# A change to a kernel

A Trainium2 kernel in raw Bass. Each change is traced through the code before it is run; then its result is given, and at the end why.

## The inputs

From the reference program:

~~~python
kernel_name = 'mk_conv_attn_hybrid_d2_conv_nhwc768_r4_7e7bc7'
~~~

The reference program's inputs, by name, type and shape:

~~~text
x: float32 [8, 32, 32, 192]
L0_conv_qkv_w: float32 [192, 576]
L0_conv_qkv_b: float32 [576]
L0_conv_proj_w: float32 [192, 192]
L0_conv_proj_b: float32 [192]
L0_conv_rel_pos_h: float32 [63, 16]
L0_conv_rel_pos_w: float32 [63, 16]
L1_attn_Wq: float32 [192, 192]
L1_attn_bq: float32 [192]
L1_attn_Wk: float32 [192, 192]
L1_attn_bk: float32 [192]
L1_attn_Wv: float32 [192, 192]
L1_attn_bv: float32 [192]
L1_ffn_W1: float32 [16, 192, 192]
L1_ffn_b1: float32 [16, 192]
L1_ffn_W2: float32 [16, 192, 192]
L1_ffn_b2: float32 [16, 192]
L1_ffn_Wg: float32 [16, 192]
L1_ffn_bg: float32 [16]
~~~

## The kernel

This version passes the check below. Parts that the changes do not touch are left out, as marked.

~~~python
from contextlib import ExitStack
import concourse.bass as bass
import numpy as np
from concourse import mybir
F32 = mybir.dt.float32
F16 = mybir.dt.float16
I32 = mybir.dt.int32
ALU = mybir.AluOpType
ACT = mybir.ActivationFunctionType
AX = mybir.AxisListType
P = 128
B, HI, WI, C = 8, 32, 32, 192
L = HI * WI
T = B * L
NH, HD = 12, 16
GH = 4
NG = NH // GH
STEPS = B * NG
CC = C // 2
KT = L // P
QH = L // 512
VW = 2 * HD
REL = HI + WI
PAIR = 2 * L
ROUNDS = T // PAIR
# ... lines 26 to 28 left out
E_N = 16
# ... lines 30 to 34 left out
def attention(nc, name, rel, scale, QK, RL, RLH, VN, OD, onehot_dram, early=None):
# ... lines 36 to 39 left out
    NA = 2 if rel else 1
    MR = 64
    BLK = QH * KT
    UNITS = GH * KT
# ... lines 44 to 48 left out
    with ExitStack() as ctx:
        def sb(n, shape, dt):
            return ctx.enter_context(nc.sbuf_tensor(f"{name}_{n}", shape, dt))
        def sem(n):
            return ctx.enter_context(nc.semaphore(f"{name}_{n}"))
        if rel:
            A = [[sb(f"qrows{i}_{c}", [KR, GH, L], F16) for c in range(NA)] for i in range(2)]
            K = [sb(f"krows{i}", [KR, GH, L], F16) for i in range(2)]
            AM = [[sb(f"qmax{i}_{h}", [P, 2, L], F16) for h in range(2)] for i in range(2)]
            KM = [sb(f"kmax{i}", [P, 2, L], F16) for i in range(2)]
        else:
            A = [[sb(f"qrows{i}", [KR, GH, L], F16)] for i in range(2)]
            K = [sb(f"krows{i}", [KR, GH, L], F16) for i in range(2)]
            AM = [[sb(f"qmax{i}", [P, 2, L], F16)] * 2 for i in range(2)]
            KM = [sb(f"kmax{i}", [P, 2, L], F16) for i in range(2)]
        V = [sb(f"v{i}", [P, KT, GH, VW], F32) for i in range(2)]
        PT = sb("probs", [P, 2, GH, 512], F32)
        MX = [sb(f"halfmax{i}", [P, UNITS, 2], F32) for i in range(2)]
        MC = sb("rowmax", [P, UNITS], F32)
# ... lines 68 to 72 left out
        psS = ctx.enter_context(nc.psum_tensor(f"{name}_psS", [P, 4, 512], F32))
        psR = ctx.enter_context(nc.psum_tensor(f"{name}_psR", [P, 3, 512], F32))
        psO = ctx.enter_context(nc.psum_tensor(f"{name}_psO", [P, 512], F32))
# ... lines 76 to 84 left out
        pvdone = sem("pvdone")
# ... lines 86 to 91 left out
        stored = [sem(f"stored{i}") for i in range(QH)]
# ... lines 93 to 98 left out
        SCORES, PVS, HALFS = 2 * BLK, BLK, QH
# ... lines 100 to 115 left out
        def number(first, last):
            at, out = 0, []
# ... lines 118 to 126 left out
        JOBS_LAST, _ = number(False, True)
# ... lines 128 to 154 left out
        def _(pool):
            def load_terms(s, buf, n):
                at = slice(HD * n, HD * n + HD)
                for c in range(NA):
                    pool.dma_start(A[buf][c][at, :, :], qk(s, TERMS[n][0], 0)).then_inc(loaded[buf], 16)
                pool.dma_start(K[buf][at, :, :], qk(s, TERMS[n][1], 1)).then_inc(loaded[buf], 16)
# ... lines 161 to 173 left out
            def load_max_rel(s, buf, r, half):
                am, at = AM[buf][half], 64 * r
                if half == 1:
                    pool.dma_start(am[at:at + HD, :, :], qk_pair(s, 0, 0, r)).then_inc(loadedm[buf], 16)
# ... lines 178 to 209 left out
            def step(s, u, last):
                for blk in range(BLK):
                    pool.wait_ge(pvdone, s * PVS + blk + 2)
                    nc.gpsimd.sem_inc(paced, 1)
                    if not last:
# ... lines 215 to 221 left out
        def _(sp):
# ... lines 223 to 227 left out
            def rel_rows(s, buf, blk):
                c, kt, qh = blk % 2, blk % KT, blk // KT
                sp.wait_ge(scores, s * SCORES + 2 * (blk - 2) + 2)
                cols = slice(512 * qh, 512 * qh + 512)
                sp.dma_start(A[buf][c][RH:RH + 8, :, cols],
                             RLH[s, kt].rearrange("i (k h) t -> (i k) h t", h=GH)[:, :, cols]).then_inc(relrow[c], 16)
            def store(s, qh, base, n):
                sp.wait_ge(ring_free, base + n + 4)
                sp.dma_start(OD[s][:, 4 * qh:4 * qh + 4, :],
                             OS[:, qh, :, :].rearrange("p (t h) d -> p t (h d)", t=4)).then_inc(stored[qh], 16)
            for qh in range(QH):
                nc.sync.sem_inc(stored[qh], 16)
            def every(rows, n):
                k, t = rows.shape
                return rows.rearrange("k (o t) -> k o t", o=1).to_broadcast([k, n, t])
            for i in range(2 if rel else 0):
                for r in range(2):
                    at = 64 * r + HD
                    sp.dma_start(KM[i][at:at + WI, :, :], every(onehot_dram[HI:REL, :], 2)).then_inc(const_km[i], 16)
                    for half in range(2):
                        cols = slice(512 * half, 512 * half + 512)
                        sp.dma_start(KM[i][at + WI:64 * r + 64, :, cols],
                                     every(onehot_dram[16 * half:16 * half + 16, cols], 2)).then_inc(const_km[i], 16)
            sp.wait_ge(loadedm[0], 16 * NLOADM)
            for i in range(2):
                if rel:
                    kh = bass.AP(onehot_dram.tensor, onehot_dram.offset, [[L, 4], [4 * L + P, KT], [1, P]])
                    for half in range(2):
                        w, h = QR + WI * half, RH + 4 * half
                        sp.dma_start(K[i][w:w + WI, :, :], every(onehot_dram[HI:REL, :], GH)).then_inc(const_dma, 16)
                        for head in range(GH):
                            sp.dma_start(K[i][h:h + 4, head, :].rearrange("k (x t) -> k x t", t=P), kh)\
                              .then_inc(const_dma, 16)
                sp.dma_start(K[i][R:R + 1, :, :], every(onehot_dram[REL:REL + 1, :], GH)).then_inc(const_dma, 16)
            row_of_maxima(0, HALVES + 4)
            def step(i, u, jobs, base, first, last):
                s = 2 * i + u
                more = not (last and u == 1)
                if early is not None and u == 0 and not first:
                    early.tokens(sp, (i - 1) * early.per, ROUNDS * PAIR // P - (ITERS - 2) * early.per if last else early.per)
                for blk in range(BLK):
                    if rel and blk % KT < KT - 2:
                        rel_rows(s, u, blk + 2)
# ... lines 271 to 276 stand in the diff
                        store(s, 0, base, back_number(jobs, u, 0, 0))
                if more:
                    row_of_maxima(1 - u, base + rows_number(jobs, u) + 4)
                else:
                    store(s, 1, base, back_number(jobs, u, 0, 1))
            for u in range(2):
                step(0, u, JOBS_FIRST, BASE0, True, False)
# ... lines 284 to 288 left out
            for qh in range(QH):
                sp.wait_ge(stored[qh], 16 * STEPS + 16)
        @block.tensor
        def _(pe):
            def job(jn, j, base, slot, free, buf, halves, rows):
                pe.wait_ge(ring_free, base + free)
                if j[0] == "max":
                    r, half, p, qt, _ = max_of(j[1])
                    b = (buf + j[2]) % 2
                    at = slice(64 * r, 64 * r + MR)
                    mm = nc.tensor.matmul(psR[:, slot, :], AM[b][half][at, p, P * qt:P * qt + P],
                                          KM[b][at, p, 512 * half:512 * half + 512], start=True, stop=True)
                elif j[0] == "rows":
                    pe.wait_ge(maxed, rows + 1)
                    mm = nc.tensor.transpose(psR[0:UNITS, slot, 0:P], MC[:, :], ident[:, :])
                else:
                    pe.wait_ge(otc, halves + QH * j[1] + j[2] + 2)
                    for qt in range(4):
                        mm = nc.tensor.transpose(psR[:, slot, P * qt:P * qt + P],
                                                 OT[:, j[2], P * qt:P * qt + P], ident[:, :])
                mm.then_inc(ring_full, 1)
            def scores_pair(buf, kt, qh, pair, n, pairs):
                pe.wait_ge(exped, pairs + n + 1)
                for j in range(2):
                    keys, queries = slice(P * kt, P * kt + P), slice(512 * qh, 512 * qh + 512)
                    h = 2 * pair + j
                    mm = nc.tensor.matmul(psS[:, (2 * n + j) % 4, :], K[buf][:, h, keys], A[buf][kt % NA][:, h, queries],
                                          start=True, stop=True)
                mm.then_inc(scores, 1)
            def pv(buf, blk, blks, halves):
                kt, qh = blk % KT, blk // KT
                pe.wait_ge(exped, 2 * (blks + blk + 1) + 2)
                if kt == 0:
                    pe.wait_ge(otc, halves + qh + 1)
                for h in range(GH):
                    mm = nc.tensor.matmul(psO[32 * h:32 * h + 32, :], V[buf][:, kt, h, :], PT[:, blk % 2, h, :],
                                          start=(kt == 0), stop=(kt == KT - 1))
                mm.then_inc(pvdone, 1)
            def step(i, u, jobs, base, first, last, slot, free):
                s = 2 * i + u
                blks, halves = s * BLK, s * QH
                pe.wait_ge(mrow, s * (16 * NROW) + 16 * NROW)
                pe.wait_ge(loaded[u], i * (16 * NLOAD) + 16 * NLOAD)
                for blk in range(BLK):
                    kt, qh = blk % KT, blk // KT
                    if blk == MAXBLK and not last:
                        pe.wait_ge(loadedm[u], i * (16 * NLOADM) + 32 * NLOADM)
                    if rel and kt >= 2:
                        pe.wait_ge(relrow[blk % 2], s * (16 * NREL) + 16 * (3 * qh + kt // 2))
# ... lines 338 to 374 left out
        def _(act):
            nc.scalar.sem_inc(exped, 2)
            nc.scalar.sem_inc(otc, 1)
            def copy_out(s, qh, before):
                act.wait_ge(pvdone, s * PVS + KT * (qh + 1) + 2)
                if before is not None:
                    act.wait_ge(ring_free, before + 4)
                nc.scalar.copy(OT[:, qh, :], psO[:, :]).then_inc(otc, 1)
            def step(i, u, first, last, before):
                s = 2 * i + u
                for n in range(2 * BLK):
                    blk, pair = n // 2, n % 2
                    act.wait_ge(scores, s * SCORES + n + 1)
                    act.wait_ge(pvdone, s * PVS + blk + 1)
# ... lines 389 to 421 left out
        def _(dve):
            nc.vector.sem_inc(pvdone, 2)
            nc.vector.sem_inc(ring_free, 3)
            def job(jn, j, base, slot, buf, steps):
# ... lines 426 to 439 left out
                else:
                    qh, half = j[2], steps * QH + j[1] * QH + j[2]
                    o = psR[:, slot, :].rearrange("p (x v) -> p x v", v=VW)
                    dve.wait_ge(ring_free, base + jn + 3)
                    nc.vector.reciprocal(RC[:, :, :], o[:, :, HD:HD + 1]).then_inc(recips, 1)
                    dve.wait_ge(recips, half + 1)
                    dve.wait_ge(stored[qh], steps * 16 + (16 * j[1] + 16))
                    nc.vector.tensor_tensor(OS[:, qh, :, :], o[:, :, 0:HD], RC[:, :, :].to_broadcast([P, 4 * GH, HD]),
                                            ALU.mult).then_inc(ring_free, 1)
# ... lines 449 to 461 left out
def project(nc, name, first, IN, W, CONST, QK, VN, RL=None, RLH=None, ON=None, X2=None):
    NT = PAIR // P
# ... lines 464 to 466 left out
    with ExitStack() as ctx:
        def sb(n, shape, dt=F32):
            return ctx.enter_context(nc.sbuf_tensor(f"{name}_{n}", shape, dt))
        def ps(n, shape):
            return ctx.enter_context(nc.psum_tensor(f"{name}_{n}", shape, F32))
        def sem(n):
            return ctx.enter_context(nc.semaphore(f"{name}_{n}"))
# ... lines 474 to 477 left out
        WQK = sb("wqk", [CC, 2, 2 * C])
# ... lines 479 to 485 left out
        PROJ = [psV[:, 0, :], psV[:, 1, :], psR[:, 0, :], psR[:, 1, :]]
        wload = sem("wload")
# ... lines 488 to 498 left out
        rsq = sem("rsq")
        gate = sem("gate")
        if first:
            X = sb("xT", [CC, 2, PAIR])
            G = sb("groupmean", [CC, CC])
            ST = sb("stats", [CC, 4, 2, 6])
            MV = sb("meanvar", [CC, 4, 2])
# ... lines 506 to 528 left out
        else:
            O = sb("attn", [P, NT, C])
            X = sb("x", [P, NT, C])
            OTs = sb("attnT", [CC, 2, 2, P])
            XM = sb("xm", [P, NT, C])
            WP = sb("wproj", [CC, 2, C])
            BP = sb("bproj", [P, C])
            ST = sb("stats", [P, NT, 6])
            MV = sb("meanvar", [P, NT, 2])
# ... lines 538 to 542 left out
            oload = sem("oload")
# ... lines 544 to 549 left out
            xm = sem("xm")
# ... lines 551 to 564 left out
        def _(sp):
            for dst, src in ((WQK, W["wqk"].rearrange("(c p) n -> p c n", p=CC)),
                             (WV, W["wv"].rearrange("(c p) n -> p c n", p=CC)),
                             (SC, CONST["sc"])):
                sp.dma_start(dst[:], src).then_inc(wload, 16)
            with nc.allow_non_contiguous_dma(reason="biases, once"):
                sp.dma_start(BQK[:, :], W["bqk"].rearrange("(m p) -> p m", p=P)).then_inc(wload, 16)
            for t in range(2):
                sp.dma_start(BV2[:, C * t:C * t + C], W["bv"].rearrange("(o n) -> o n", o=1).to_broadcast([P, C]))\
                  .then_inc(wload, 16)
            if first:
                sp.dma_start(G[:, :], CONST["group"]).then_inc(wload, 16)
                sp.wait_ge(preset, 3)
                for r in range(2):
                    for h in range(GH):
                        for hw in range(2):
                            row = 64 * r + HD * h
                            with nc.allow_non_contiguous_dma(reason="a small table, once"):
                                sp.dma_start(RT[row:row + HD, hw, :, h], W["relT"][hw]).then_inc(wload, 16)
            else:
                sp.dma_start(WP[:], W["proj_w"].rearrange("(c p) n -> p c n", p=CC)).then_inc(wload, 16)
                sp.dma_start(BP[:, :], W["proj_b"].rearrange("(o n) -> o n", o=1).to_broadcast([P, C]))\
                  .then_inc(wload, 16)
# ... lines 588 to 598 left out
            with sp.Fori(0, ROUNDS) as j:
                if not first:
                    for q in range(4):
# ... lines 602 to 604 left out
                        sp.dma_start(dst, X[:, 4 * q:4 * q + 4, :]).then_inc(x2st, 16)
# ... lines 606 to 611 left out
                for b in range(2):
                    for g in range(NG):
                        sp.dma_start(VN[j * (2 * NG) + (b * NG + g)],
                                     VT[:, b * KT:b * KT + KT, GH * g:GH * g + GH, :]).then_inc(vst, 16)
                if first:
                    for g in range(NG):
                        sp.wait_ge(rlo, j * NR + (2 * NR // NG, NR)[g // 2] + 4)
# ... lines 619 to 629 left out
            sp.wait_ge(qkst, ROUNDS * 192 + 16)
            sp.wait_ge(vst, ROUNDS * 96 + 16)
            if first:
                sp.wait_ge(rst, ROUNDS * 384 + 16)
            else:
                sp.wait_ge(x2st, ROUNDS * 64 + 16)
        @block.gpsimd
        def _(pool):
# ... lines 638 to 642 left out
            pool.wait_ge(wload, NW)
            pool.wait_ge(preset, 3 if first else 2)
            with pool.Fori(0, ROUNDS) as j:
                if first:
# ... lines 647 to 649 left out
                    pool.dma_start(X[:, :, :], src).then_inc(xload, 16)
                    pool.wait_ge(dchain, j * DC + DC)
                    nc.gpsimd.tensor_tensor(RS[:, :], VE[:, :], HALF[:, :], ALU.pow).then_inc(rsq, 1)
                else:
# ... lines 654 to 656 left out
                    for b in range(2):
                        for g in range(NG):
                            pool.dma_start(O[:, KT * b:KT * b + KT, GH * HD * g:GH * HD * g + GH * HD],
                                           ON[j * (2 * NG) + (b * NG + g)])\
                                .then_inc(oload, 16)
# ... lines 662 to 664 left out
                    nc.gpsimd.tensor_tensor(X[:, :, :], X[:, :, :], BP[:, :].rearrange("p (o c) -> p o c", o=1)
                                            .to_broadcast([P, NT, C]), ALU.add).then_inc(xb, 1)
                    for q in range(NT // 4):
                        pool.wait_ge(st, j * (3 * NT // 4) + (3 * q + 3))
                        nc.gpsimd.tensor_tensor(RS[:, 4 * q:4 * q + 4], VE[:, 4 * q:4 * q + 4],
                                                HALF[:, 4 * q:4 * q + 4], ALU.pow).then_inc(rsq, 1)
        @block.tensor
        def _(pe):
            pe.wait_ge(wload, NW)
# ... lines 674 to 680 left out
            def turn_attn(i, j):
                if i == 0:
                    pe.wait_ge(oload, j * 96 + 96)
# ... lines 684 to 686 left out
                for c in range(2):
                    mm = nc.tensor.transpose(psQ[0:CC, i % 2, P * c:P * c + P], O[:, i, CC * c:CC * c + CC], ident[:, :])
                mm.then_inc(otp, 1)
            def proj(i, j):
                pe.wait_ge(ots, j * NT + i + 3)
                pe.wait_ge(x2, j * NT + i + 1)
                for c in range(2):
                    mm = nc.tensor.matmul(PROJ[i % 4][:, 0:C], OTs[:, i % 2, c, :], WP[:, c, :], start=(c == 0), stop=(c == 1))
                mm.then_inc(pps, 1)
            def turn_x(i, j):
                pe.wait_ge(xm, j * NT + i + 1)
                if i >= 2:
                    pe.wait_ge(xnorm, j * NT + i)
                for c in range(2):
                    mm = nc.tensor.transpose(psR[0:CC, 2 + i % 2, P * c:P * c + P], XM[:, i, CC * c:CC * c + CC],
                                             ident[:, :])
                mm.then_inc(xtp, 1)
            def round_of(j, last):
# ... lines 705 to 716 left out
                for m in range(NCH):
                    for q in range(PAIR // 512):
# ... lines 719 to 721 left out
                        for c in range(2):
                            mm = nc.tensor.matmul(psQ[:, n % 2, :], WQK[:, c, P * m:P * m + P],
                                                  XN[:, c, 512 * q:512 * q + 512], start=(c == 0), stop=(c == 1))
                        mm.then_inc(qps, 1)
# ... lines 726 to 729 left out
                for t in range(NT):
# ... lines 731 to 734 left out
                    for c in range(2):
                        mm = nc.tensor.matmul(psV[:, t // 2 % 2, C * (t % 2):C * (t % 2) + C],
                                              XN[:, c, P * t:P * t + P], WV[:, c, :], start=(c == 0), stop=(c == 1))
                    if t % 2 == 1:
                        mm.then_inc(vps, 1)
                if ahead:
                    pe.wait_ge(dchain, (j + 1) * DC + DC)
                if first:
                    for n in range(0, NR, 2):
# ... lines 744 to 751 left out
                        for x in range(RX):
                            for i, (part, of) in enumerate(((0, 0), (0, 1), (1, 0))):
                                for side in range(2):
# ... lines 755 to 765 left out
                                    mm = nc.tensor.matmul(o[:, :, x, :], table.rearrange("p k h -> p (k h)"),
                                                          q[:, :, xx, :] if hw == 0 else q[:, :, :, xx],
                                                          start=(i == 0), stop=(i == 2))
                                    if x == RX - 1 and i == 2:
                                        mm.then_inc(rps, 1)
# ... lines 771 to 777 left out
        def _(act):
            nc.scalar.sem_inc(qf, 2)
            act.wait_ge(wload, NW)
# ... lines 781 to 826 left out
        def _(dve):
# ... lines 828 to 835 left out
            dve.wait_ge(wload, NW)
# ... lines 837 to 841 left out
            def link(j, n, ins):
                ins.then_inc(dchain, 1)
                dve.wait_ge(dchain, j * DC + n)
            def channel_moments(j):
                dve.wait_ge(xload, j * 16 + 16)
                for k in range(4):
                    c, b = k % 2, k // 2
                    for h in range(2):
                        t = b * L + 512 * h
                        ins = nc.vector.bn_stats(ST[:, k, h, :], X[:, c, t:t + 512])
                link(j, 1, ins)
                nc.vector.sem_inc(gate, 1)
                for k in range(4):
                    ins = nc.vector.bn_aggr(MV[:, k, :], ST[:, k, :, :].rearrange("p h s -> p (h s)"))
# ... lines 856 to 865 left out
            def group_norm(j):
                dve.wait_ge(rsq, j + 1)
                dve.wait_ge(vt, j * (NT // 2) + 2)
                for k in range(4):
                    c, b = k % 2, k // 2
                    nc.vector.tensor_scalar(XN[:, c, b * L:b * L + L], X[:, c, b * L:b * L + L], GM[:, k:k + 1],
                                            RS[:, k:k + 1], ALU.subtract, ALU.mult).then_inc(xnorm, 1)
            def residual_and_norm(j):
                dve.wait_ge(xb, j + 1)
                for q in range(NT // 4 + 1):
                    tiles = range(4 * q, 4 * q + 4)
                    at = j * (3 * NT // 4) + 3 * q
                    if q < NT // 4:
                        for t in tiles:
                            dve.wait_ge(pps, j * NT + (t + 1))
                            nc.vector.tensor_tensor(X[:, t, :], PROJ[t % 4][:, 0:C], X[:, t, :], ALU.add).then_inc(x2, 1)
                        dve.wait_ge(x2, j * NT + (4 * q + 4 + 4))
                        for t in tiles:
                            ins = nc.vector.bn_stats(ST[:, t, :], X[:, t, :])
                        ins.then_inc(st, 1)
                        dve.wait_ge(st, at + 1)
                        nc.vector.sem_inc(gate, 1)
                        for t in tiles:
                            ins = nc.vector.bn_aggr(MV[:, t, :], ST[:, t, :])
                        ins.then_inc(st, 1)
                        dve.wait_ge(st, at + 2)
                        nc.vector.tensor_scalar(VE[:, 4 * q:4 * q + 4], MV[:, 4 * q:4 * q + 4, 1], EPS, None, ALU.add)\
                            .then_inc(st, 1)
                    if q > 0:
                        dve.wait_ge(rsq, j * (NT // 4) + q)
                        for t in range(4 * q - 4, 4 * q):
                            nc.vector.tensor_scalar(XM[:, t, :], X[:, t, :], MV[:, t, 0:1], RS[:, t:t + 1],
                                                    ALU.subtract, ALU.mult).then_inc(xm, 1)
            def low_half(j, m, tokens=slice(0, PAIR)):
                dve.wait_ge(hi, j * NCH + m + 1)
                dve.wait_ge(qkst, j * 192 + 16)
                half = nc.vector.scalar_tensor_tensor(HL[1][:, m, tokens], QF[:, m, tokens], SC[:, m:m + 1],
                                                      HL[0][:, m, tokens], ALU.mult, ALU.subtract)
                if tokens.stop != PAIR:
# ... lines 905 to 907 left out
            def round_of(j, last):
                ahead = first and not last
# ... lines 910 to 917 left out
                for n in range(NT // 2):
# ... lines 919 to 923 left out
                    nc.vector.tensor_tensor(
                        VT[:, 2 * n:2 * n + 2, :, 0:HD].rearrange("p t h d -> p (t h) d"),
                        psV[:, n % 2, 0:2 * C].rearrange("p (x d) -> p x d", d=HD),
                        BV2[:, :].rearrange("p (x d) -> p x d", d=HD), ALU.add).then_inc(vt, 1)
                if not first:
                    low_half(j, 1)
                else:
                    for n, (g, hw, x0, _) in enumerate(BANKS):
                        if n % 4 == 3 and n // 4 < PAIR // 512:
                            at = 512 * (n // 4)
                            low_half(j, NCH - 1, slice(at, at + 512))
# ... lines 935 to 937 left out
                        for b in range(2):
                            a = nc.vector.tensor_tensor(dst[b], src[b], high[b], ALU.subtract)
# ... lines 940 to 947 left out
                group_variance(0)
                group_norm(0)
            with dve.Fori(0, ROUNDS - 1) as j:
                round_of(j, False)
            round_of(ROUNDS - 1, True)
CAP = T
NTILE = T // P + E_N
# ... lines 955 to 961 stand in the diff
        def sb(n, shape, dt=F32):
            return ctx.enter_context(nc.sbuf_tensor(f"{name}_{n}", shape, dt))
        def ps(n, shape):
# ... lines 965 to 979 stand in the diff
        OH = sb("chosen", [P, NT, E_N])
        PRE = [sb(f"chosenUpTo{i}", [P, NT, E_N]) for i in range(2)]
        RUN = sb("chosenBefore", [P, E_N])
        DESC = sb("descending", [P, NT, E_N])
        EB = sb("expertBase", [P, NT, E_N])
        PW = sb("place", [P, NT, E_N])
        PO = sb("placeOf", [P, NT, 1])
        POI = sb("placeOfInt", [P, ROUNDS, NT], I32)
        IDF = sb("tokenIds", [P, ROUNDS * NT])
        IDI = sb("tokenIdsInt", [P, ROUNDS * NT], I32)
        TRI = sb("before", [P, P])
        ONE = sb("ones", [P, P])
# ... lines 992 to 998 left out
        GE = sb("past", [P, E_N])
        GEE = sb("pastEnds", [P, E_N])
        JP = sb("tileNumber", [P, 1])
        TL = sb("tileList", [P, 1])
        START = sb("tileStart", [P, 1])
        BASE = sb("tileBase", [P, 1])
        ROW = sb("slotRow", [P, 1], I32)
# ... lines 1006 to 1018 stand in the diff
        ch = sem("ch")
        xtp = sem("xtp")
        xts = sem("xts")
        lg = sem("lg")
        rk = sem("rk")
        scat = sem("scat")
        ids = sem("ids")
        fin = sem("fin")
# ... lines 1027 to 1034 stand in the diff
        block = ctx.enter_context(nc.Block())
        @block.sync
        def _(sp):
            def load_attn(r):
                for b in range(2):
# ... lines 1040 to 1046 stand in the diff
            sp.wait_ge(made, NMADE)
            sp.dma_start(SLOTS.rearrange("(p n) o -> p (n o)", p=P), FILL[:, :]).then_inc(filled, 16)
            for r in range(ROUNDS):
                if r + 2 < ROUNDS:
                    sp.wait_ge(x3, r + 1)
                    load_attn(r + 2)
                sp.wait_ge(nm, r * NM + 3)
                sp.wait_ge(rsq, r + 1)
                sp.dma_start(X3[r * PAIR:r * PAIR + PAIR, :].rearrange("(t p) c -> p t c", p=P), XR[:, tiles(r), :])\
                  .then_inc(x3st, 16)
            sp.wait_ge(x3st, ROUNDS * 16)
        @block.gpsimd
        def _(pool):
            make_identity(nc, pool, ident, made)
            nc.gpsimd.memset(ONE[:, :], 1.0).then_inc(made, 1)
            pool.wait_ge(made, 3)
            nc.gpsimd.affine_select(out=TRI[:, :], in_=ONE[:, :], compare_op=ALU.is_gt, fill=0.0, base=0,
                                    pattern=[[1, P]], channel_multiplier=-1).then_inc(made, 1)
            nc.gpsimd.affine_select(out=UPTO[:, :], in_=ONE[0:E_N, 0:E_N], compare_op=ALU.is_ge, fill=0.0, base=0,
# ... lines 1066 to 1070 left out
            nc.gpsimd.iota(IDF[:, :], [[P, ROUNDS * NT]], base=0, channel_multiplier=1, **exact).then_inc(made, 1)
# ... lines 1072 to 1075 left out
            pool.wait_ge(made, NMADE)
            def root(r):
                pool.wait_ge(nm, r * NM + 4)
                nc.gpsimd.tensor_tensor(XR[:, tiles(r), C + 1:C + 2], VE[:, :, :], HALF[:, :, :], ALU.pow)\
                    .then_inc(rsq, 1)
            def list_tokens(r, t0, t1):
                for t in range(t0, t1):
                    pool.indirect_dma_start(SLOTS, bass.IndirectOffsetOnAxis(ap=POI[:, r, t:t + 1], axis=0),
# ... lines 1084 to 1096 stand in the diff
            pool.indirect_dma_start(SL[:, :], None, SLOTS.rearrange("(r p) o -> r (p o)", p=P),
                                    bass.IndirectOffsetOnAxis(ap=ROW[0:NTILE, 0:1], axis=0)).then_inc(slots, 16)
        @block.tensor
# ... lines 1100 to 1130 stand in the diff
            nc.tensor.matmul(psK[:, 0:E_N], NTB[:, :], UPTO[:, :], start=True, stop=True).then_inc(fin, 1)
            pe.wait_ge(fin, 16)
            nc.tensor.transpose(psC[0:1, 0:P], TL[:, :], ident[:, :]).then_inc(fin, 1)
            pe.wait_ge(fin, 19)
            nc.tensor.transpose(psK[:, 0:NTILE], SLF[:, :], ident[0:NTILE, 0:NTILE]).then_inc(fin, 1)
        @block.scalar
        def _(act):
            for r in range(ROUNDS):
                for n in range(NT // 2):
                    act.wait_ge(xtp, r * (NT // 2) + (n + 1))
                    for t in range(2):
                        a = nc.scalar.copy(XT[:, :, P * (2 * n + t):P * (2 * n + t + 1)],
                                           psT[0:CC, n % 4, 2 * P * t:2 * P * t + 2 * P]
                                           .rearrange("p (c t) -> p c t", c=2))
# ... lines 1145 to 1156 stand in the diff
                    ins = nc.vector.tensor_tensor(x, x, Os[r % 2][:, b].rearrange("p g t c -> p t g c"), ALU.add)
                ins.then_inc(x3, 1)
                dve.wait_ge(x3, r + 1)
                for t in range(NT):
                    ins = nc.vector.bn_stats(ST[:, t, :], X[:, t, 0:C])
                ins.then_inc(nm, 1)
                dve.wait_ge(nm, at + 1)
                for t in range(NT):
# ... lines 1165 to 1188 stand in the diff
                link(nc.vector.tensor_tensor(EQ[:, :, :], EQ[:, :, :], DESC[:, :, :], ALU.mult))
                link(nc.vector.tensor_reduce(LM[:, :, :], EQ[:, :, :], AX.X, ALU.max))
                link(nc.vector.tensor_tensor(OH[:, :, :], DESC[:, :, :], LM[:, :, :].to_broadcast([P, NT, E_N]),
                                             ALU.is_equal))
                link(nc.vector.tensor_copy(PRE[0][:, 0, :], RUN[:, :]))
                link(nc.vector.tensor_copy(PRE[0][:, 1:NT, :], OH[:, 0:NT - 1, :]))
                for k in range(NPRE):
                    old, new, d = PRE[k % 2], PRE[(k + 1) % 2], 1 << k
                    nc.vector.tensor_copy(new[:, 0:d, :], old[:, 0:d, :])
                    link(nc.vector.tensor_tensor(new[:, d:NT, :], old[:, d:NT, :], old[:, 0:NT - d, :], ALU.add))
                link(nc.vector.tensor_tensor(RUN[:, :], PRE[NPRE % 2][:, NT - 1, :], OH[:, NT - 1, :], ALU.add))
                dve.wait_ge(rk, r + 1)
                link(nc.vector.tensor_tensor(PW[:, :, :], psK[:, 0:NT * E_N].rearrange("p (t e) -> p t e", e=E_N),
                                             EB[:, :, :], ALU.add))
                link(nc.vector.tensor_tensor(PW[:, :, :], PW[:, :, :], OH[:, :, :], ALU.mult))
                link(nc.vector.tensor_reduce(PO[:, :, :], PW[:, :, :], AX.X, ALU.add))
# ... lines 1205 to 1213 stand in the diff
                dve.wait_ge(fin, at)
            dve.wait_ge(fin, 1)
            step(2, nc.vector.tensor_scalar(NTi[:, :], psC[0:E_N, 0:1], float(P - 1), None, ALU.add))
            step(3, nc.vector.tensor_scalar(NTi[:, :], NTi[:, :], 7, None, ALU.arith_shift_right))
            step(4, nc.vector.tensor_copy(NTe[:, :], NTi[:, :]))
            step(5, nc.vector.tensor_copy(NTB[:, :], NTe[:, :].to_broadcast([E_N, P])))
            dve.wait_ge(fin, 6)
            step(7, nc.vector.tensor_copy(END[:, :], psK[:, 0:E_N]))
            step(8, nc.vector.tensor_scalar(GE[:, :], END[:, :], JP[:, :], None, ALU.is_le))
            step(9, nc.vector.tensor_tensor(GEE[:, :], GE[:, :], END[:, :], ALU.mult))
            step(10, nc.vector.tensor_reduce(TL[:, :], GE[:, :], AX.X, ALU.add))
            step(11, nc.vector.tensor_reduce(START[:, :], GEE[:, :], AX.X, ALU.max))
            step(12, nc.vector.tensor_tensor(START[:, :], JP[:, :], START[:, :], ALU.subtract))
            step(13, nc.vector.tensor_scalar(BASE[:, :], TL[:, :], float(CAP // P), None, ALU.mult))
            step(14, nc.vector.tensor_tensor(START[:, :], START[:, :], BASE[:, :], ALU.add))
# ... lines 1229 to 1231 left out
            step(18, nc.vector.tensor_copy(TR[:, :], psC[0:1, 0:P]))
# ... lines 1233 to 1235 left out
            step(21, nc.vector.tensor_copy(IXA[:, :], psK[:, 0:NTILE]))
def experts(nc, name, X3, W, wl, WDONE, TLs, IXA, OUT):
# ... lines 1238 to 1241 left out
    with ExitStack() as ctx:
        def sb(n, shape, dt=F32):
            return ctx.enter_context(nc.sbuf_tensor(f"{name}_{n}", shape, dt))
        def ps(n, shape):
            return ctx.enter_context(nc.psum_tensor(f"{name}_{n}", shape, F32))
        def sem(n):
            return ctx.enter_context(nc.semaphore(f"{name}_{n}"))
# ... lines 1249 to 1251 left out
        XM = sb("xm", [P, 2, C])
        XT = sb("xmT", [CC + 1, 2, 2, P])
# ... lines 1254 to 1257 left out
        psX = ps("psX", [P, 2, 512])
        psH = ps("psH", [P, 2, 512])
        psG = ps("psG", [P, 2, 512])
        psY = ps("psY", [P, 2, 512])
# ... lines 1262 to 1266 left out
        xm = sem("xm")
# ... lines 1268 to 1278 left out
        def _(pool):
            make_identity(nc, pool, ident, made)
            pool.wait_ge(made, 2)
            nc.gpsimd.memset(XT[CC:CC + 1], 1.0).then_inc(made, 1)
# ... lines 1283 to 1293 left out
            with pool.Fori(0, NTILE // UN) as i:
                nc.gpsimd.tensor_copy(IX[:, :], IXA[:, bass.ds(i * UN, UN)]).then_inc(ix, 1)
# ... lines 1296 to 1312 left out
        def _(pe):
            pe.wait_ge(made, 5)
            pe.wait_ge(wl, WDONE)
            def turn(dst, src, done):
                for c in range(2):
                    mm = nc.tensor.transpose(dst[0:CC, P * c:P * c + P], src[:, CC * c:CC * c + CC], ident[:, :])
                mm.then_inc(done, 1)
            def layer(dst, xT, w, e, done):
                for c in range(2):
                    k = CC + c
                    mm = nc.tensor.matmul(dst[:, 0:C], xT[0:k, c, :], w[0:k, c, bass.ds(e, 1), :]
                                          .rearrange("p o n -> p (o n)"), start=(c == 0), stop=(c == 1))
                mm.then_inc(done, 1)
            with pe.Fori(0, NTILE // UN) as i:
                ex = [None] * UN
                for k in range(UN + 3):
                    n = i * UN
                    if k < UN:
                        pe.wait_ge(xm, n + (k + 1))
                        pe.wait_ge(xts, n + (k + 1))
                        turn(psX[:, k % 2, :], XM[:, k % 2, :], xtp)
                    if 1 <= k <= UN:
# ... lines 1335 to 1338 left out
                        layer(psH[:, m % 2, :], XT[:, m % 2], WA, ex[m], hp)
# ... lines 1340 to 1350 left out
        def _(act):
# ... lines 1352 to 1357 left out
            with act.Fori(0, NTILE // UN) as i:
                n = i * UN
                for k in range(UN + 2):
                    if k < UN:
                        act.wait_ge(xtp, n + (k + 1 + 2))
                        act.wait_ge(hp, n + (k + 1))
                        to_sbuf(XT[:, k % 2], psX[:, k % 2, :], xts)
# ... lines 1365 to 1374 left out
        def _(dve):
# ... lines 1376 to 1379 left out
            with dve.Fori(0, NTILE // UN) as i:
                n = i * UN
                for k in range(UN + 4):
                    if k < UN:
# ... lines 1384 to 1386 left out
                        nc.vector.tensor_scalar(XM[:, p, :], XG[:, q, 0:C], XG[:, q, C:C + 1], XG[:, q, C + 1:CM],
                                                ALU.subtract, ALU.mult).then_inc(xm, 1)
                    if k >= 4:
                        m = k - 4
                        dve.wait_ge(yp, n + (m + 1 + 2))
                        dve.wait_ge(free, n + (m + 1))
                        nc.vector.tensor_tensor(Y[:, m % NB, :], psY[:, m % 2, 0:C], XG[:, m % NB, 0:C], ALU.add)\
                            .then_inc(ys, 1)
class Early:
    per = 6
    XDONE = 16 * (STEPS // 2 - 1)
    WDONE = 16 * 6
# ... lines 1399 to 1410 stand in the diff
            sp.dma_start(w[0:CC, part], wt.rearrange("(c p) e n -> c p e n", p=CC)[part]).then_inc(self.wl, 16)
        else:
            sp.dma_start(w[CC:CC + 1, 1], bias.rearrange("(o e) n -> o e n", o=1)).then_inc(self.wl, 16)
def hybrid_block(nc, a, out):
    def dram(n, shape, dt=F32):
        return nc.dram_tensor(n, shape, dt, kind=DRAM_KIND).ap()
    QK1 = dram("qk1", (STEPS, 2, 2, GH * HD, L), F16)
    RL1 = dram("rel1", (STEPS, 2, P, L), F16)
    RLH1 = dram("relh1", (STEPS, KT, 2, 4 * GH, L), F16)
    VN1 = dram("v1", (STEPS, P, KT, GH, VW))
    O1 = dram("attn1", (STEPS, P, KT, GH * HD))
    X2 = dram("x2", (T, C))
    QK2 = dram("qk2", (STEPS, 2, 2, GH * HD, L), F16)
    VN2 = dram("v2", (STEPS, P, KT, GH, VW))
    O2 = dram("attn2", (STEPS, P, KT, GH * HD))
    X3 = dram("x3", (T, CM))
    SLOTS = dram("slots", (LIST, 1), I32)
    const = {"group": a["group"], "sc": a["sc1"]}
    project(nc, "p1", True, a["xT"], {"wqk": a["c_wqk"], "bqk": a["c_bqk"], "wv": a["c_wv"], "bv": a["c_bv"],
                                      "relT": a["relT"]}, const, QK1, VN1, RL=RL1, RLH=RLH1)
    attention(nc, "a1", True, 1.0, QK1, RL1, RLH1, VN1, O1, a["onehot"])
    const = {"group": a["group"], "sc": a["sc2"]}
    project(nc, "p2", False, a["x"], {"wqk": a["a_wqk"], "bqk": a["a_bqk"], "wv": a["a_wv"], "bv": a["a_bv"],
                                      "proj_w": a["proj_w"], "proj_b": a["proj_b"]}, const, QK2, VN2, ON=O1, X2=X2)
    with ExitStack() as ctx:
        early = Early(nc, ctx, X2, ((a["w1"], a["b1"]), (a["w2"], a["b2"])))
# ... lines 1437 to 1443 stand in the diff
    t = np.arange(L)
    onehot = np.zeros((REL + 2, L), np.float16)
    onehot[t // WI, t] = 1
    onehot[HI + t % WI, t] = 1
    onehot[REL] = MAXSCALE
    c = np.arange(CC)
    n = C // GROUPS
    group = ((c[:, None] // n == c[None, :] // n) / n).astype(np.float32)
    rows = np.arange(NCH)[None, :] * P + np.arange(P)[:, None]
    sc1 = np.where(rows < C, 1.0, HD ** -0.5).astype(np.float32)
    return {"onehot": onehot, "group": group, "sc1": sc1, "sc2": np.ones((P, NCH), np.float32)}
def kernel(**inputs):
# ... lines 1456 to 1460 left out
    given = {
        "x": x, "xT": x.T,
# ... lines 1463 to 1468 left out
        "wg": i["L1_ffn_Wg"].T, "bg": i["L1_ffn_bg"],
# ... lines 1470 to 1483 left out
~~~

## The check

Each version is built for the chip and then run in the instruction-level simulator with its race detector on. The run must end, and the outputs must be finite and agree with the reference within bounds. A version can fail by a data race, a semaphore race, a deadlock, NaN or inf, wrong values, a read of memory that it has not written, or a refusal by the build. The simulator fills memory that was never written with NaN and refuses most reads of bytes that still belong to an earlier tile.

## Change 1, to the kernel above

~~~diff
--- before.py
+++ after.py
@@ -271,6 +271,12 @@
                     if early is not None and first and blk % 5 == 3:
                         sp.wait_ge(pvdone, s * PVS + blk + 2)
                         early.weights(sp, u, blk // 5)
+                    if early is not None and last and u == 0 and blk == 6:
+                        for qh in range(QH):
+                            sp.wait_ge(stored[qh], 16 + 16 * 2 * NG)
+                    if early is not None and last and u == 0 and blk in range(6, 12):
+                        sp.wait_ge(pvdone, s * PVS + blk + 2)
+                        early.attn(sp, OD, blk - 6)
                     if blk == 4 and not (first and u == 0):
                         store(s - 1, 1, base, back_number(jobs, u, -1, 1))
                     if blk == KT + 4:
@@ -955,7 +961,7 @@
 LIST = E_N * CAP + NTILE * P
 CM = C + 2
 EMPTY = 1 << 20
-def route(nc, name, XR, xl, X2DONE, ON, WG, BG, X3, SLOTS, TR, IXA):
+def route(nc, name, early, ON, WG, BG, X3, SLOTS, TR, IXA):
     NT = PAIR // P
     EPS = 1e-5
     with ExitStack() as ctx:
@@ -965,15 +971,17 @@
             return ctx.enter_context(nc.psum_tensor(f"{name}_{n}", shape, F32))
         def sem(n):
             return ctx.enter_context(nc.semaphore(f"{name}_{n}"))
-        Os = [sb(f"attn{i}", [P, 2, NG, KT, GH * HD]) for i in range(2)]
-        XMs = [sb(f"xm{i}", [P, NT, C]) for i in range(2)]
-        XT = sb("xmT", [CC, 2, PAIR])
+        XR = early.X
+        Os = [early.O, sb("attn", [P, 2, NG, KT, GH * HD])]
+        XT = sb("xT", [CC, 2, PAIR])
         ST = sb("stats", [P, NT, 6])
         MV = sb("meanvar", [P, NT, 2])
         VE = sb("variance", [P, NT, 1])
         HALF = sb("half", [P, NT, 1])
         WGs = sb("wg", [CC, 2, E_N])
         BGs = sb("bg", [P, E_N])
+        WS = sb("wgSums", [P, E_N])
+        MS = sb("meanPart", [P, NT, E_N])
         LG = sb("logits", [P, NT, E_N])
         LM = sb("top", [P, NT, 1])
         EQ = sb("isTop", [P, NT, E_N])
@@ -1006,13 +1014,14 @@
         SL = sb("slotsOfTile", [NTILE, P], I32)
         SLF = sb("slotsOfTileF", [NTILE, P])
         psT = ps("psT", [P, 4, 512])
-        psL = ps("psL", [P, 512])
+        psL = ps("psL", [P, 2, 512])
         psK = ps("psK", [P, 512])
         psC = ps("psC", [P, 512])
         made = sem("made")
         wload = sem("wload")
         filled = sem("filled")
-        oload = [sem(f"oload{i}") for i in range(2)]
+        oload = [early.ol, sem("oload")]
+        wsum = sem("wsum")
         x3 = sem("x3")
         x3st = sem("x3st")
         nm = sem("nm")
@@ -1027,8 +1036,8 @@
         slots = sem("slots")
         rsq = sem("rsq")
         NPRE = NT.bit_length() - 1
-        CH = 13 + NPRE
-        NM = 5
+        CH = 16 + NPRE
+        NM = 4
         NMADE = 12
         def tiles(r):
             return slice(NT * r, NT * r + NT)
@@ -1040,7 +1049,6 @@
                     for g in range(NG):
                         sp.dma_start(Os[r % 2][:, b, g, :, :], ON[r * (2 * NG) + (b * NG + g)])\
                           .then_inc(oload[r % 2], 16)
-            load_attn(0)
             sp.dma_start(WGs[:], WG.rearrange("(c p) n -> p c n", p=CC)).then_inc(wload, 16)
             sp.dma_start(BGs[:, :], BG.rearrange("(o n) -> o n", o=1).to_broadcast([P, E_N])).then_inc(wload, 16)
             load_attn(1)
@@ -1084,13 +1092,14 @@
                                             IDI[:, NT * r + t:NT * r + t + 1], None).then_inc(scat, 16)
             root(0)
             root(1)
+            root(2)
             pool.wait_ge(filled, 16)
             pool.wait_ge(ids, 1)
             for r in range(ROUNDS):
                 pool.wait_ge(ch, r * CH + CH)
                 list_tokens(r, 0, NT // 2)
-                if r + 2 < ROUNDS:
-                    root(r + 2)
+                if r + 3 < ROUNDS:
+                    root(r + 3)
                 list_tokens(r, NT // 2, NT)
             pool.wait_ge(scat, ROUNDS * 16 * NT)
             pool.wait_ge(fin, 15)
@@ -1100,31 +1109,41 @@
         def _(pe):
             pe.wait_ge(made, NMADE)
             pe.wait_ge(wload, 32)
-            for r in range(ROUNDS):
-                XM = XMs[r % 2]
-                pe.wait_ge(nm, r * NM + 5)
+            for c in range(2):
+                mm = nc.tensor.matmul(psC[:, 0:E_N], ONE[0:CC, :], WGs[:, c, :], start=(c == 0), stop=(c == 1))
+            mm.then_inc(wsum, 1)
+            def logits(r):
+                pe.wait_ge(x3, r + 1)
                 for t in range(NT):
                     n = r * (NT // 2) + t // 2
                     if t % 2 == 0 and n >= 4:
                         pe.wait_ge(xts, n - 3)
                     for c in range(2):
                         at = 2 * P * (t % 2) + P * c
-                        mm = nc.tensor.transpose(psT[0:CC, t // 2 % 4, at:at + P], XM[:, t, CC * c:CC * c + CC],
+                        mm = nc.tensor.transpose(psT[0:CC, t // 2 % 4, at:at + P], XR[:, NT * r + t, CC * c:CC * c + CC],
                                                  ident[:, :])
                     if t % 2 == 1:
                         mm.then_inc(xtp, 1)
                 pe.wait_ge(xts, r * (NT // 2) + NT // 2)
+                if r >= 2:
+                    pe.wait_ge(ch, (r - 2) * CH + 2)
                 for t in range(NT):
                     for c in range(2):
-                        mm = nc.tensor.matmul(psL[:, E_N * t:E_N * t + E_N], XT[:, c, P * t:P * t + P], WGs[:, c, :],
+                        mm = nc.tensor.matmul(psL[:, r % 2, E_N * t:E_N * t + E_N], XT[:, c, P * t:P * t + P], WGs[:, c, :],
                                               start=(c == 0), stop=(c == 1))
                 mm.then_inc(lg, 1)
-                pe.wait_ge(ch, r * CH + 6)
+            def ranks(r):
+                pe.wait_ge(ch, r * CH + 9)
                 nc.tensor.matmul(psK[:, 0:NT * E_N], TRI[:, :], OH[:, :, :].rearrange("p t e -> p (t e)"),
                                  start=True, stop=False)
-                pe.wait_ge(ch, r * CH + (8 + NPRE))
+                pe.wait_ge(ch, r * CH + (11 + NPRE))
                 nc.tensor.matmul(psK[:, 0:NT * E_N], ONE[:, :], PRE[NPRE % 2][:, :, :].rearrange("p t e -> p (t e)"),
                                  start=False, stop=True).then_inc(rk, 1)
+            logits(0)
+            for r in range(ROUNDS):
+                if r + 1 < ROUNDS:
+                    logits(r + 1)
+                ranks(r)
             pe.wait_ge(ch, ROUNDS * CH)
             nc.tensor.matmul(psC[0:E_N, 0:1], RUN[:, :], ONE[:, 0:1], start=True, stop=True).then_inc(fin, 1)
             pe.wait_ge(fin, 5)
@@ -1145,12 +1164,11 @@
                     a.then_inc(xts, 1)
         @block.vector
         def _(dve):
-            dve.wait_ge(wload, 32)
             dve.wait_ge(made, NMADE)
-            dve.wait_ge(xl, X2DONE)
+            dve.wait_ge(early.xl, early.XDONE)
             nc.vector.tensor_copy(IDI[:, :], IDF[:, :]).then_inc(ids, 1)
             def normalise(r):
-                X, XM, at = XR[:, tiles(r), :], XMs[r % 2], r * NM
+                X, at = XR[:, tiles(r), :], r * NM
                 dve.wait_ge(oload[r % 2], r // 2 * 96 + 96)
                 for b in range(2):
                     x = X[:, KT * b:KT * b + KT, 0:C].rearrange("p t (g c) -> p t g c", g=NG)
@@ -1165,24 +1183,27 @@
                     ins = nc.vector.bn_aggr(MV[:, t, :], ST[:, t, :])
                 ins.then_inc(nm, 1)
                 dve.wait_ge(nm, at + 2)
+                if r >= 1:
+                    dve.wait_ge(rsq, r)
                 nc.vector.tensor_copy(X[:, :, C:C + 1], MV[:, :, 0:1]).then_inc(nm, 1)
                 nc.vector.tensor_scalar(VE[:, :, :], MV[:, :, 1:2], EPS, None, ALU.add).then_inc(nm, 1)
-                dve.wait_ge(nm, at + 4)
-                dve.wait_ge(rsq, r + 1)
-                for t in range(NT):
-                    ins = nc.vector.tensor_scalar(XM[:, t, :], X[:, t, 0:C], X[:, t, C:C + 1], X[:, t, C + 1:C + 2],
-                                                  ALU.subtract, ALU.mult)
-                ins.then_inc(nm, 1)
             def choose(r):
                 n = [0]
                 def link(ins):
                     n[0] += 1
                     ins.then_inc(ch, 1)
                     dve.wait_ge(ch, r * CH + n[0])
+                X = XR[:, tiles(r), :]
+                wide = [P, NT, E_N]
+                link(nc.vector.tensor_tensor(MS[:, :, :], X[:, :, C:C + 1].to_broadcast(wide),
+                                             WS[:, :].rearrange("p (o e) -> p o e", o=1).to_broadcast(wide), ALU.mult))
                 dve.wait_ge(lg, r + 1)
-                link(nc.vector.tensor_tensor(LG[:, :, :], psL[:, 0:NT * E_N].rearrange("p (t e) -> p t e", e=E_N),
-                                             BGs[:, :].rearrange("p (o e) -> p o e", o=1).to_broadcast([P, NT, E_N]),
-                                             ALU.add))
+                link(nc.vector.tensor_tensor(LG[:, :, :], psL[:, r % 2, 0:NT * E_N].rearrange("p (t e) -> p t e", e=E_N),
+                                             MS[:, :, :], ALU.subtract))
+                dve.wait_ge(rsq, r + 1)
+                link(nc.vector.tensor_tensor(LG[:, :, :], LG[:, :, :], X[:, :, C + 1:C + 2].to_broadcast(wide), ALU.mult))
+                link(nc.vector.tensor_tensor(LG[:, :, :], LG[:, :, :],
+                                             BGs[:, :].rearrange("p (o e) -> p o e", o=1).to_broadcast(wide), ALU.add))
                 link(nc.vector.tensor_reduce(LM[:, :, :], LG[:, :, :], AX.X, ALU.max))
                 link(nc.vector.tensor_tensor(EQ[:, :, :], LG[:, :, :], LM[:, :, :].to_broadcast([P, NT, E_N]),
                                              ALU.is_equal))
@@ -1205,9 +1226,14 @@
                 link(nc.vector.tensor_copy(POI[:, r, :], PO[:, :, 0]))
                 assert n[0] == CH
             normalise(0)
+            dve.wait_ge(wload, 32)
+            dve.wait_ge(wsum, 1)
+            nc.vector.tensor_copy(WS[:, :], psC[:, 0:E_N]).then_inc(wsum, 1)
+            normalise(1)
+            dve.wait_ge(wsum, 2)
             for r in range(ROUNDS):
-                if r + 1 < ROUNDS:
-                    normalise(r + 1)
+                if r + 2 < ROUNDS:
+                    normalise(r + 2)
                 choose(r)
             def step(at, ins):
                 ins.then_inc(fin, 1)
@@ -1399,12 +1425,16 @@
     def __init__(self, nc, ctx, X2, weights):
         self.X = ctx.enter_context(nc.sbuf_tensor("f_x", [P, T // P, CM], F32))
         self.W = [ctx.enter_context(nc.sbuf_tensor(f"f_w{i}", [CC + 1, 2, E_N, C], F32)) for i in (1, 2)]
+        self.O = ctx.enter_context(nc.sbuf_tensor("f_attn", [P, 2, NG, KT, GH * HD], F32))
         self.xl = ctx.enter_context(nc.semaphore("f_xl"))
+        self.ol = ctx.enter_context(nc.semaphore("f_ol"))
         self.wl = ctx.enter_context(nc.semaphore("f_wl"))
         self.X2, self.given = X2, weights
     def tokens(self, sp, t0, n):
         sp.dma_start(self.X[:, bass.ds(t0, n), 0:C],
                      self.X2[bass.ds(t0 * P, n * P), :].rearrange("(t p) c -> p t c", p=P)).then_inc(self.xl, 16)
+    def attn(self, sp, OD, n):
+        sp.dma_start(self.O[:, n // NG, n % NG, :, :], OD[n]).then_inc(self.ol, 16)
     def weights(self, sp, i, part):
         w, (wt, bias) = self.W[i], self.given[i]
         if part < 2:
@@ -1437,7 +1467,7 @@
         TR = ctx.enter_context(nc.sbuf_tensor("f_tileExpert", [1, P], I32))
         IXA = ctx.enter_context(nc.sbuf_tensor("f_slotsAll", [P, NTILE], I32))
         attention(nc, "a2", False, 1.0 / float(np.sqrt(C)), QK2, None, None, VN2, O2, a["onehot"], early)
-        route(nc, "r", early.X, early.xl, early.XDONE, O2, a["wg"], a["bg"], X3, SLOTS, TR, IXA)
+        route(nc, "r", early, O2, a["wg"], a["bg"], X3, SLOTS, TR, IXA)
         experts(nc, "e", X3, early.W, early.wl, early.WDONE, TR, IXA, out)
 DRAM_KIND = "Internal"
 def constants():
~~~

### Trace

1. Hunks in order.
 - Attention SP `step`: at `last and u == 0`, `blk == 6` waits on `stored[qh]`; blocks 6 to 11 wait on `pvdone` and issue `early.attn`.
 - `route` signature takes `early`.
 - Route SBUF: `XR = early.X`, `Os[0] = early.O`, `XMs` gone, `WS` and `MS` new.
 - Route PSUM and semaphores: `psL` becomes two banks; `oload[0]` is `early.ol`; `wsum` is new.
 - `CH = 16 + NPRE`, `NM = 4`.
 - `load_attn(0)` removed.
 - Pool: `root(2)` up front, then `root(r + 3)`.
 - PE: column sums of `WGs` into `psC`; `logits(r + 1)` goes ahead of `ranks(r)`.
 - DVE: `wload` wait moved; `normalise` loses XM and its `nm`/`rsq` waits, gains `rsq >= r`; `choose` gains three links; prologue of two normalises.
 - `Early`: `f_attn`, `f_ol`, `attn`. The call site changes.

2. Constants: STEPS=24, NG=3, KT=8, QH=2, BLK=16, ROUNDS=4, NT=16, NPRE=4, CH=20, NM=4.

3. Space. `f_attn` is 2·3·8·64·4 = 12288 B. During a2, Early holds X 64·194·4 = 49664, W 2·24576 = 49152 and O 12288, that is 111104; TR and IXA add 832. The printed attention tensors come to A 16384, K 16384, AM 8192, KM 8192, V 8192, PT 16384, MX 512, MC 128 = 74368. That is 186304 so far. The declarations of OT, OS, RC and ident are left out; their uses imply about 4096+2048+64+512. Near 193 KB against about 208 KiB, with some 20 KB spare. Route drops two XM buffers (24576) and adds 1088, while one Os moves to Early. No space fault shows. PSUM in route: 4+2+1+1 = 8 banks, exactly the eight that exist.

4. Does early.attn read OD before it is stored? It reads OD[0..5]. `stored[qh]` starts at 16 and each store adds 16, so 16+16·6 = 112 means steps 0 to 5 if stores do not overlap. The DVE waits `stored[qh] >= steps*16 + 16*j[1] + 16` before rewriting OS, and `store` waits for `ring_free` from that write. Store n is therefore issued only after store n-1 completed, so partial 16ths from two DMAs cannot mix. The wait at s=22 is sound for both halves.

5. Can these SP waits hang? At s=22, blk=11 the target is `pvdone` 22·16+13, i.e. blocks 0 to 10 finished. What PE needs from SP by then is `mrow` and the stores that free OS space, both issued in the previous step; `store(s-1, 1)` is issued at blk 4, before the new waits. `store(s, 0)` comes at blk 12. The `blk == 6` wait is on stores long issued. No cycle in the printed lines.

6. `early.ol` count: six DMAs of 16 give 96. `normalise(0)` waits 96. `load_attn(2)` uses `oload[0]` after `x3 >= 1`, by which time the first 96 are in, and `normalise(2)` waits 192. `oload[1]`: 96 for r=1, 192 for r=3. The Trainium skill's page on DMA warns that two DMAs on one semaphore can satisfy a partial count; every wait here is for the full total of what is issued. Layout: `O[:, n // NG, n % NG]` from OD[n] matches b*NG+g for r=0.

7. Link counts. New choose: MS 1, LG-MS 2, times rstd 3, plus bias 4, LM 5, EQ 6, mult 7, LM 8, OH 9, PRE copies 10 and 11, scans 12 to 15, RUN 16, PW 17 and 18, PO 19, POI 20. `ranks` waits 9 (OH) and 11+4 = 15 (last scan). `assert n[0] == CH` holds at 20.

8. `nm` counts: bn_stats 1, bn_aggr 2, column C 3, VE 4. `root` waits r·4+4, SP waits r·4+3 and `rsq` r+1. All agree.

9. VE is one buffer. Does normalise(r+1) overwrite it while Pool reads? `dve.wait_ge(rsq, r)` before the VE write requires root(r-1). MV is rewritten by bn_aggr only after a later `nm` wait that covers its readers. Closed.

10. Removing `dve.wait_ge(nm, at + 4)`: is column C read stale by link 1 in the same engine? The Trainium skill's Vector page says the DRAIN does not make a same-engine read-after-write safe, so a semaphore is needed. For r=0, normalise(1) waits `nm >= 5`, which needs all four of round 0. For r=1, normalise(2) waits `nm >= 9`. For r=2, normalise(3) waits 13 ahead of choose(1). For r=3 no later normalise exists, but choose(1) and choose(2) wait on `ch` increments of DVE instructions issued after the column copy; the Trainium skill's PSUM page gives the VectorE queue as strict FIFO, and the Vector page says one intervening DVE op already removes the stale read. Forty linked instructions stand in between. Column C+1 is covered by `rsq >= r+1` before link 3.

11. WS: PE's `wsum` 1 follows `made`, `wload` and the two matmuls; the DVE waits 1, copies, increments to 2, and waits 2 before choose. Only one increment can meet each value. `psC` is next written after `ch >= 80`. Operands: ONE[0:96, 128] by WGs [96, 16] gives [128, 16], legal.

12. PE/DVE on `psL`: logits(r) for r≥2 waits (r-2)·20+2, the link reading that same bank. The other bank may be read while PE writes this one; 512 fp32 fill one bank each, so no collision.

13. XT is single. ACT overwrites it for round r+1 after `xtp` of transposes queued behind round r's matmuls; matmuls complete in program order per the Trainium skill's TensorE page. `psT`: within a round pair n waits `xts >= n-3`; each round ends with `xts` full. psK's two matmuls stay adjacent, so `start=False` adds to the right bits. PRE, OH: rewritten in choose(r+1), after `rk >= r+1`.

14. PE reads XR columns 0:192 after `x3 >= r+1`; later writes touch only columns C and C+1. Never-written columns are not read.

15. Deadlock walk. DVE: norm0, WS, norm1, norm2, choose0, norm3, choose1, choose2, choose3. norm2 needs root(1) (nm 8), norm3 needs root(2) (nm 12), both issued before Pool's `ch` waits. root(3) needs nm 16, from norm3, which does not depend on it; choose(3) needs it, and Pool reaches it after choose(0). PE: logits0, logits1 (x3 2), ranks0, logits2 (x3 3, ch 2), ranks1, logits3 (x3 4, ch 22), ranks2, ranks3. choose(0) needs rk 1, which needs x3 2, done already. norm3 needs `load_attn(3)`, which SP issues after x3 2, `nm` 3 and rsq 1. No cycle.

16. Values: (x·W − mean·ΣW)·rstd + b equals the normalised logits. The subtraction changes only fp32 rounding; a token nearly tied between two experts could flip, which is unlikely among 8192 but not excluded.

17. Weighing: no ordering, count or space fault was found. The riskiest access is link 1 of choose(3) reading column C without its own `nm` wait, closed by the `ch` waits in choose(1) and choose(2). Remaining doubt is a near-tie in routing and the unprinted attention lines. The forecast is a pass.

Verdict before the run: it passes the check (chance of passing: 89 in 100).

### Result

The version passed the check.

## Why change 1 passed

A near version failed with a data race:

~~~text
PsumBankConflict: PSUM bank conflict (core 0): DVE READ(r_psL) and the earlier PE WRITE(r_psL) both use PSUM bank 4, partitions 0-31, and nothing orders them: the earlier instruction is PE instruction #12913 and engine DVE is only synchronized with PE instructions through #12858.
Prior Instruction I-15467 :  PE Matmult out=[dt.float32@r_psL_set+432:[[512, 128], [1, 16]]] in=[dt.float32@r_wg_set:[[32, 96], [1, 16]], dt.float32@r_xT_set+1408:[[4096, 96], [1, 128]]] start_tensor_calc=True stop_tensor_calc=False tile_size=(128, 128) tile_position=(0, 0) 
[cut]
~~~

From that version to this one:

~~~diff
--- before.py
+++ after.py
@@ -272,4 +272,7 @@
                         sp.wait_ge(pvdone, s * PVS + blk + 2)
                         early.weights(sp, u, blk // 5)
+                    if early is not None and last and u == 0 and blk == 6:
+                        for qh in range(QH):
+                            sp.wait_ge(stored[qh], 16 + 16 * 2 * NG)
                     if early is not None and last and u == 0 and blk in range(6, 12):
                         sp.wait_ge(pvdone, s * PVS + blk + 2)
@@ -1012,5 +1015,5 @@
         SLF = sb("slotsOfTileF", [NTILE, P])
         psT = ps("psT", [P, 4, 512])
-        psL = ps("psL", [P, 512])
+        psL = ps("psL", [P, 2, 512])
         psK = ps("psK", [P, 512])
         psC = ps("psC", [P, 512])
@@ -1127,6 +1130,5 @@
                 for t in range(NT):
                     for c in range(2):
-                        at = NT * E_N * (r % 2) + E_N * t
-                        mm = nc.tensor.matmul(psL[:, at:at + E_N], XT[:, c, P * t:P * t + P], WGs[:, c, :],
+                        mm = nc.tensor.matmul(psL[:, r % 2, E_N * t:E_N * t + E_N], XT[:, c, P * t:P * t + P], WGs[:, c, :],
                                               start=(c == 0), stop=(c == 1))
                 mm.then_inc(lg, 1)
@@ -1192,10 +1194,10 @@
                     ins.then_inc(ch, 1)
                     dve.wait_ge(ch, r * CH + n[0])
-                X, at = XR[:, tiles(r), :], NT * E_N * (r % 2)
+                X = XR[:, tiles(r), :]
                 wide = [P, NT, E_N]
                 link(nc.vector.tensor_tensor(MS[:, :, :], X[:, :, C:C + 1].to_broadcast(wide),
                                              WS[:, :].rearrange("p (o e) -> p o e", o=1).to_broadcast(wide), ALU.mult))
                 dve.wait_ge(lg, r + 1)
-                link(nc.vector.tensor_tensor(LG[:, :, :], psL[:, at:at + NT * E_N].rearrange("p (t e) -> p t e", e=E_N),
+                link(nc.vector.tensor_tensor(LG[:, :, :], psL[:, r % 2, 0:NT * E_N].rearrange("p (t e) -> p t e", e=E_N),
                                              MS[:, :, :], ALU.subtract))
                 dve.wait_ge(rsq, r + 1)
~~~

`logits(r + 1)` now runs on PE before `ranks(r)`, so PE fills `psL` for one round while `choose(r)` on DVE reads the previous one. The deciding rule is in the Trainium skill's PSUM page and the message: a TensorE write and a VectorE read must not share a bank and quadrant unordered, even at disjoint columns.

`psL = ps("psL", [P, 2, 512])` with `psL[:, r % 2, ...]` on both engines gives each parity its own bank. `pe.wait_ge(ch, (r - 2) * CH + 2)` then holds a bank's reuse until the subtraction that reads it is done.

The near version had the same overlap in one bank, offset by `NT * E_N * (r % 2)`. Its message names a PE write at `r_psL_set+432`: 432 = 256 + 16·11, tile 11 of the odd half, against a DVE read in bank 4. The instruction count fits too: #12913 − #12858 = 55 = 32 transposes + 23 matmuls, which fits `logits(1)` after the last matmul of `logits(0)`; `logits(3)` after `ranks(1)` would give the same count. The read is that of `choose(0)` or `choose(2)`, likely the first, and in the even half either way; its columns are cut. The other hunk, the wait on `stored[qh]` at `blk == 6`, orders the stores of O2 before `early.attn` reads it and has no part in this message. `dve.wait_ge(lg, r + 1)` orders the writes of the round being read, not those of `logits(r + 1)`.

The trace in hindsight. The forecast was right. Step 12 decided it: it gave the two banks and the reuse wait, `(r-2)·20+2`, which is 2 for round 2 and 22 for round 3. Steps 13 and 15 support it on XT, psK and the PE order. Step 3 rested partly on left-out declarations (OT, OS, RC, ident), and step 5 on the printed lines only. The pass settles, for the checker, the space doubt, the possible hang and the routing near-tie of step 16 on the inputs tested. For the chip, step 10's column-C read rests on the intervening linked DVE instructions; not run there.

To carry over. When a change lets PE compute the next round's PSUM result while DVE still reads the last one, check that the two rounds sit in different banks, not just different columns, and that a wait on the reader guards each bank's reuse.
